# A change to a kernel

A Trainium2 kernel in raw Bass. Each change is traced through the code before it is run; then its result is given, and at the end why.

## The inputs

From the reference program:

~~~python
kernel_name = 'mk_seq_postln_d1_jaxref_r4_a902ff'
_drawn_inputs = setup_inputs
def setup_inputs(seed: int=0):
    np.random.seed(seed)
    _w = jnp.asarray
    def _L0_attn_setup():
        import jax, jax.numpy as jnp
        import numpy as np
        DIM = 256
        N_HEADS = 16
        HEAD_DIM = DIM // N_HEADS
        SCALE = HEAD_DIM ** (-0.5)
        key = jax.random.key(seed)
        k1, k2, k3 = jax.random.split(key, 3)
        x = jax.random.normal(k1, (4, 512, DIM), dtype=jnp.float32)
        w_qkv = jax.random.normal(k2, (DIM, 3 * DIM), dtype=jnp.float32) * DIM ** (-0.5)
        w_proj = jax.random.normal(k3, (DIM, DIM), dtype=jnp.float32) * DIM ** (-0.5)
        b_proj = jnp.zeros((DIM,), dtype=jnp.float32)
        return {'x': x, 'w_qkv': w_qkv, 'w_proj': w_proj, 'b_proj': b_proj}
    _L0_attn_in = _L0_attn_setup()
    def _L0_ffn_setup():
        import jax, jax.numpy as jnp
        import numpy as np
        B, C, D = (2, 512, 256)
        I = 512
        E, K = (8, 2)
        CF = 1.25
        key = jax.random.key(seed)
        k1, k2, k3, k4 = jax.random.split(key, 4)
        scale = 0.02
        return {'hidden_states': jax.random.normal(k1, (B, C, D), jnp.float32), 'Wg': jax.random.normal(k2, (E, D), jnp.float32) * scale, 'W1': jax.random.normal(k3, (E, D, 2 * I), jnp.float32) * scale, 'W2': jax.random.normal(k4, (E, I, D), jnp.float32) * scale}
    _L0_ffn_in = _L0_ffn_setup()
    _d = {'L0_attn_x': _L0_attn_in['x'], 'L0_attn_w_qkv': _L0_attn_in['w_qkv'], 'L0_attn_w_proj': _L0_attn_in['w_proj'], 'L0_attn_b_proj': _L0_attn_in['b_proj'], 'L0_ffn_Wg': _L0_ffn_in['Wg'], 'L0_ffn_W1': _L0_ffn_in['W1'], 'L0_ffn_W2': _L0_ffn_in['W2']}
    _x0 = _d['L0_attn_x']
    _d['L0_attn_x'] = jax.random.normal(jax.random.fold_in(jax.random.key(seed), 1), (32, 512, 256), dtype=_x0.dtype)
    del _x0
    return _d
def setup_inputs(seed=0):
    import zlib
    import numpy as np
    out = dict(_drawn_inputs(seed))
    spreads = {'L0_attn_b_proj': (0.0, 0.1)}
    factors = {'L0_ffn_Wg': 3.652, 'L0_ffn_W1': 3.188, 'L0_ffn_W2': 3.181}
    for name, (base, spread) in spreads.items():
        noise = np.random.default_rng([zlib.crc32(name.encode()), seed]).standard_normal(out[name].shape)
        drawn = base * np.exp(spread * noise) if base else spread * noise
        out[name] = jnp.asarray(drawn.astype(out[name].dtype))
    for name, factor in factors.items():
        out[name] = (out[name] * factor).astype(out[name].dtype)
    return out
~~~

## The kernel

This version passes the check below. Parts that the changes do not touch are left out, as marked.

~~~python
import math
from contextlib import ExitStack
import concourse.bass as bass
from concourse import mybir
P = 128
TILES = 4
SEQ = P * TILES
DIM = 256
KT = DIM // P
HEADS = 16
HD = DIM // HEADS
GROUPS = 4
HG = HEADS // GROUPS
GP = HG * HD
TERMS = 3
STACK = TERMS * HD
AUG = 2
HALF = P // 2
PAIRS = HG // 2
UNITS = HG * TILES
# ... lines 21 to 23 left out
EXPERTS = 8
# ... lines 25 to 27 left out
SCALE = HD ** -0.5
# ... lines 29 to 31 left out
COL = 32
# ... lines 33 to 40 left out
ORDER = [
    [0, 1, "xT", 2, "pv", 3],
# ... lines 43 to 66 left out
OFFSETS = {"xT": 1, "qk": 1, "v": 1, "turn": -1, "oT": -1, "proj": -1, "peak": 0,
           "x1T": -2, "logit": -2, "logitT": -2, "place": -2}
OFFSET = {n: OFFSETS[n.rstrip("0123")] for n in NAMES}
OFFSET["turn0"], OFFSET["peak3"] = 0, -1
HALVED = ("xT", "x1T", "oT", "qk", "v")
# ... lines 72 to 77 left out
BANKS = 7
# ... lines 79 to 94 left out
def wait_emptied(engine, s_free, by_and_value):
    by, value = by_and_value
    wait(engine, s_free[by], value)
class Iteration:
# ... lines 99 to 105 left out
    def on(self, offset):
        return not self.known or 0 <= self.b + offset < self.n_seq
    def counted(self, last, shift, items, offset):
        total = 0
        for c in range(-1, self.b + shift + 1):
            for item in items:
                total += 0 <= c + offset(item) < self.n_seq
                if c == self.b + shift and item == last:
# ... lines 114 to 117 left out
    def emptied(self, name, shift=0, piece=-1):
        last = pieces_of(name)[piece]
        by = int(last in BY_DVE)
        return by, self.counted(last, shift, BY_DVE if by else BY_ACT, lambda piece: OFFSET[piece[0]])
# ... lines 122 to 125 left out
    def before(self, turn):
        i, ago = PLACE[turn] - BANKS, 0
        while True:
# ... lines 129 to 133 left out
            off = 0 if kind == "rows" else OFFSET[which[0]] if kind == "round" else cols_of(which // UNITS)[1]
            if self.on(off - ago):
# ... lines 136 to 161 left out
class Plan:
# ... lines 163 to 172 left out
    def rows(self, engine, n):
        last = self.blank if n < self.whole else 2 * self.blank + 1
        return engine.value_load(self.numbers[0:1, 0, n:n + 1], min_val=0, max_val=last)
# ... lines 176 to 181 left out
def attention(nc, x, w_qkv, w_proj, b_proj, w_gate, x1_dram, table, stacks, probs, weights, plan):
# ... lines 183 to 189 left out
    with ExitStack() as ctx:
# ... lines 191 to 196 left out
        ps = [psum(f"ps{i}", [P, SEQ]) for i in range(BANKS)]
        ps_pv = psum("ps_pv", [P, SEQ])
        ident = sb("ident", [P, P])
        before = sb("before", [P, P], BF16)
# ... lines 201 to 210 left out
        gate_rows = sb("gate_rows", [EXPERTS, DIM])
        gate_t = sb("gate_t", [P, KT, COL])
# ... lines 213 to 215 left out
        x_t = sb("x_t", [P, KT, SEQ])
        x_t_hi = sb("x_t_hi", [P, KT, SEQ], F32R)
        x_t_lo = sb("x_t_lo", [P, KT, SEQ], F32R)
        qk = [sb(f"qk{i}", [P, 2, SEQ]) for i in range(2)]
        v_part = sb("v_part", [P, SEQ])
        qk_hi = [sb(f"qk_hi{i}", [P, 4, SEQ], F32R) for i in range(2)]
        qk_lo = [sb(f"qk_lo{i}", [P, 4, SEQ], F32R) for i in range(2)]
        v = [sb(f"v{i}", [P, TILES, HEADS, HD + 1]) for i in range(2)]
# ... lines 224 to 246 left out
        count = sb("count", [P, TILES, EXPERTS])
        row_count = sb("row_count", [P, EXPERTS], BF16)
        carry = sb("carry", [P, EXPERTS], BF16)
# ... lines 250 to 264 left out
        s_zero = sem("s_zero")
        s_pad = sem("s_pad")
        s_weights = sem("s_weights")
        s_wqk = sem("s_wqk")
        s_blank = sem("s_blank")
        s_gate = sem("s_gate")
# ... lines 271 to 284 left out
        s_free = [sem("s_free_act"), sem("s_free_dve")]
        s_xhi, s_xlo = sem("s_xhi"), sem("s_xlo")
        s_hi, s_lo = sem("s_hi"), sem("s_lo")
        s_qk, s_v = sem("s_qk"), sem("s_v")
# ... lines 289 to 304 left out
        def _(sp):
            sp.dma_start(xs[0][:].rearrange("p t c -> p (t c)"), x_rows[0]).then_inc(s_x[0], 16)
            sp.dma_start(w_in[:], w_qkv.rearrange("(k p) n -> p k n", p=P)).then_inc(s_weights, 16)
            sp.dma_start(w_out[:], w_proj.rearrange("(k p) n -> p k n", p=P)).then_inc(s_weights, 16)
            sp.dma_start(gate_rows[:], w_gate).then_inc(s_weights, 16)
            sp.dma_start(bias[:], b_proj.rearrange("(a n) -> a n", a=1).to_broadcast([P, DIM])).then_inc(s_weights, 16)
            sp.dma_start(xs[1][:].rearrange("p t c -> p (t c)"), x_rows[1]).then_inc(s_x[1], 16)
            def body(it):
                b = it.b
                for s in range(4):
                    g, off = (s + 1) % 4, 0 if s < 3 else 1
                    if it.on(off):
                        wait(sp, s_cols, (b + (off - 1)) * 64 + (UNITS * (g + 1)))
                        settle(sp, s_waited_sp)
                        sp.wait_ge(s_lo, (b + off) * 4 + 4)
                        if it.known and b + off == 0:
                            sp.wait_ge(s_pad, 2 * g + 2)
                        par = (it.odd + off) % 2
                        m, first = g // 2, GP * (g % 2)
                        hi, lo = qk_hi[par], qk_lo[par]
                        for half_ in range(2):
                            part = slice(first + half_ * (GP // 2), first + (half_ + 1) * (GP // 2))
                            for r, (a, c) in enumerate([(hi, hi), (lo, hi), (hi, lo)]):
                                rows = slice(HALF * half_ + HD * r, HALF * half_ + HD * (r + 1))
                                sp.dma_start(q_stack[g][rows].bitcast(F32), a[part, m, :].bitcast(F32)).then_inc(s_stack[g], 16)
                                sp.dma_start(k_stack[g][rows].bitcast(F32), c[part, 2 + m, :].bitcast(F32)).then_inc(s_stack[g], 16)
                    g, off = (s - 1) % 4, 0 if s > 0 else -1
                    if it.on(off):
                        wait_emptied(sp, s_free, it.emptied(f"peak{g}"))
# ... lines 334 to 337 left out
                    if s == 0 and it.on(-2):
# ... lines 339 to 341 left out
                    if s == 3 and it.on(2) and not (it.known and b < 0):
                        wait(sp, s_xb, b + 1)
                        settle(sp, s_waited_sp)
                        if it.on(0):
                            sp.wait_ge(s_full, it.full("xT", -1))
# ... lines 347 to 364 left out
        def _(pool):
            pool.memset(ident[:], 0.0).then_inc(s_const, 1)
# ... lines 367 to 374 left out
            pool.wait_ge(s_const, 6)
            pool.affine_select(out=ident[:], in_=ident[:], compare_op=ALU.not_equal, fill=1.0, base=0,
                               pattern=[[-1, P]], channel_multiplier=1).then_inc(s_const, 1)
            pool.affine_select(out=before[:], in_=before[:], compare_op=ALU.is_gt, fill=0.0, base=0,
                               pattern=[[1, P]], channel_multiplier=-1).then_inc(s_const, 1)
            pool.wait_ge(s_blank, 1)
            pool.memset(blank[:].bitcast(U32)[:, :, C_ID:C_ID + 1], FAR).then_inc(s_blank, 1)
            for g in range(GROUPS):
                for half_ in range(2):
                    rows = slice(HALF * half_ + 32, HALF * half_ + HALF)
                    if g + half_ == 0:
                        pool.wait_ge(s_blank, 2)
                    else:
                        pool.wait_ge(s_pad, 2 * g + half_)
                    pool.memset(k_stack[g][rows].bitcast(F32), 1.0).then_inc(s_pad, 1)
            pool.wait_ge(s_pad, 2 * GROUPS)
            pool.iota(steps[:], [[SEQ, per]], base=0, channel_multiplier=0,
                      allow_small_or_imprecise_dtypes=True).then_inc(s_plan, 1)
            pool.wait_ge(s_plan, 1)
            pool.iota(chunk_no[:], [[1, plan.n_chunks]], base=0, channel_multiplier=0,
                      allow_small_or_imprecise_dtypes=True).then_inc(s_plan, 1)
            pool.wait_ge(s_plan, 2)
            pool.iota(half_no[:], [[1, plan.n_halves]], base=0, channel_multiplier=0,
                      allow_small_or_imprecise_dtypes=True).then_inc(s_plan, 1)
            pool.wait_ge(s_plan, 3)
            pool.wait_ge(s_weights, 64)
            def body(it):
                b = it.b
                def add_values(n):
                    wait_emptied(pool, s_free, it.emptied(f"v{n}"))
# ... lines 405 to 411 stand in the diff
                        pool.wait_ge(s_xhi, (b + 1) * KT + (n + 1))
                        pool.tensor_tensor(x_t_lo[:, n, :], x_t[:, n, :], x_t_hi[:, n, :].bitcast(F32),
                                           ALU.subtract).then_inc(s_xlo, 1)
                    par = (it.odd + 1) % 2
                    for n in range(4):
                        wait_emptied(pool, s_free, it.emptied(f"qk{n}"))
                        pool.tensor_tensor(qk[n % 2][:, 0], qk[n % 2][:, 0], qk[n % 2][:, 1], ALU.add).then_inc(s_qk, 1)
                        pool.wait_ge(s_qk, (b + 1) * 4 + (n + 1))
                        pool.tensor_copy(qk_hi[par][:, n, :], qk[n % 2][:, 0]).then_inc(s_hi, 1)
                        pool.wait_ge(s_hi, (b + 1) * 4 + (n + 1))
                        pool.tensor_tensor(qk_lo[par][:, n, :], qk[n % 2][:, 0], qk_hi[par][:, n, :].bitcast(F32),
                                           ALU.subtract).then_inc(s_lo, 1)
                if it.on(1):
                    add_values(0)
                if it.on(-2):
                    pool.wait_ge(s_slot, b - 1)
                    pool.wait_ge(s_fill, (b - 1) * (16 * EXPERTS) if it.filling else 16 * EXPERTS * per)
                    settle(pool, s_waited_pool)
                    for k in range(TOPK):
                        for t in range(TILES):
                            c = k * TILES + t
                            pool.indirect_dma_start(
                                table, bass.IndirectOffsetOnAxis(ap=slot[:, c:c + 1], axis=0), row[it.odd][:, t, :], None,
                                bounds_check=EXPERTS * cap - 1, oob_is_err=False).then_inc(s_scatter, 16)
                if it.on(-1):
                    pool.wait_ge(s_bn, 8 * b)
                    settle(pool, s_waited_pool)
                    pool.tensor_scalar(var_eps[:], mv[:, :, 1], EPS, None, ALU.add).then_inc(s_pool, 1)
                    pool.wait_ge(s_pool, 2 * b - 1)
                    pool.tensor_tensor(rstd[:], var_eps[:], half[:], ALU.pow).then_inc(s_pool, 1)
                    pool.wait_ge(s_pool, 2 * b)
                    wait(pool, s_scatter, (b - 2) * (16 * TOPK * TILES))
                    wait(pool, s_y, (b - 2) * 16)
                    settle(pool, s_waited_pool)
                    for t in range(0 if it.known and b == n_seq else TILES):
                        pool.tensor_scalar(row[1 - it.odd][:, t, 0:DIM], y[:, t, :], mv[:, t, 0:1], rstd[:, t:t + 1],
                                           ALU.subtract, ALU.mult).then_inc(s_x1, 1)
                if it.on(1):
                    add_values(1)
                if it.on(1):
                    pool.wait_ge(s_x[1 - it.odd], it.pairs(1))
                    if it.on(-1):
                        wait_emptied(pool, s_free, it.emptied("proj1"))
                    pool.tensor_tensor(xb[(it.odd + 1) % 2][:], xs[1 - it.odd][:],
                                       bias[:].rearrange("p (a c) -> p a c", a=1).to_broadcast([P, TILES, DIM]),
                                       ALU.add).then_inc(s_xb, 1)
            iterations(pool, n_seq, body, per)
# ... lines 459 to 473 stand in the diff
                    wait(pe, s_max, (it.b - ago) * ALL + (which + 1))
                elif kind == "cols":
                    g, off = cols_of(which // UNITS)
                    wait(pe, s_exp, (it.b + (off - ago)) * ALL + (UNITS * g + which % UNITS + 1))
                elif kind == "round":
                    wait_emptied(pe, s_free, it.emptied(which[0], -ago, which[1]))
            def round_(it, name):
                b = it.b
                banks = [ps[it.bank(("round", piece))] for piece in pieces_of(name)]
                ps_m = banks[0]
                for piece in pieces_of(name):
                    wait_bank(it, ("round", piece))
                kind, n = name.rstrip("0123"), int(name[-1]) if name[-1].isdigit() else 0
                def result_of(earlier, shift=0):
                    wait_emptied(pe, s_free, it.emptied(earlier, shift))
                def turn_halves(tiles):
                    for i, tile in enumerate(tiles):
                        for a, bank in enumerate(banks):
                            part = slice(a * HALF, (a + 1) * HALF)
                            last = pe.transpose(bank[0:tile.shape[1], i * HALF:(i + 1) * HALF], tile[part],
                                                ident[part, part])
                    return last
                if kind == "peak":
                    pe.wait_ge(s_parts, (b + OFFSET[name]) * GROUPS + (n + 1))
                    last = pe.transpose(ps_m[0:2 * UNITS, 0:P], peak_parts[n % 2][:].bitcast(F32), ident[:])
                elif kind == "xT":
                    pe.wait_ge(s_x[1 - it.odd], it.pairs(1))
# ... lines 501 to 506 stand in the diff
                            for a, bank in enumerate(banks):
                                part = slice(a * HALF, (a + 1) * HALF)
                                last = pe.matmul(bank[:], w[part, k, n, :], tok[part, k, :], start=k + p == 0,
                                                 stop=(k, p) == (KT - 1, 2))
                elif kind == "v":
                    if n == 0:
                        pe.wait_ge(s_xlo, (b + 1) * KT + KT)
                    for t in range(2):
                        tok = slice((2 * n + t) * P, (2 * n + t + 1) * P)
                        for k in range(KT):
                            for p, (xt, w) in enumerate([(x_t_hi, w_v_hi), (x_t_hi, w_v_lo), (x_t_lo, w_v_hi)]):
                                for a, bank in enumerate(banks):
                                    part = slice(a * HALF, (a + 1) * HALF)
                                    last = pe.matmul(bank[:, t * DIM:(t + 1) * DIM], xt[part, k, tok], w[part, k, :],
                                                     start=k + p == 0, stop=(k, p) == (KT - 1, 2))
                elif kind == "turn":
                    pe.wait_ge(s_pvout, (b + OFFSET[name]) * GROUPS + (n + 1))
                    for t in range(TILES):
                        last = pe.transpose(ps_m[:, t * P:(t + 1) * P], pv[:, t * P:(t + 1) * P], ident[:])
                elif kind == "oT":
                    pe.wait_ge(s_o, (b + OFFSET["oT"]) * GROUPS + GROUPS)
                    last = turn_halves([o[:, t, k * P:(k + 1) * P] for k in range(KT) for t in range(TILES)])
                elif kind == "proj":
                    if n == 0:
                        result_of("oT")
                    for t in range(2):
                        tok = slice((2 * n + t) * P, (2 * n + t + 1) * P)
                        for k in range(KT):
                            last = pe.matmul(ps_m[:, t * DIM:(t + 1) * DIM], o_t[:, k, tok], w_out[:, k, :],
                                             start=k == 0, stop=k == KT - 1)
                elif kind == "x1T":
                    pe.wait_ge(s_x1, (b - 1) * TILES)
                    last = turn_halves([row[it.odd][:, t, k * P:(k + 1) * P] for k in range(KT) for t in range(TILES)])
                elif kind == "logit":
                    result_of("x1T")
                    for h in range(2):
                        for k in range(KT):
                            c = COL * (KT * h + k)
                            last = pe.matmul(ps_m[c:c + COL, 0:2 * P].rearrange("p (c q) -> p c q", c=2), gate_t[:, k, :],
                                             x1_t[:, k, :].rearrange("p (c h q) -> p h c q", c=2, h=2)[:, h],
                                             start=True, stop=True)
                elif kind == "logitT":
                    result_of("logit")
                    for c in range(2):
                        last = pe.transpose(ps_m[:, c * P:(c + 1) * P], logit_t[:, c * P:(c + 1) * P], ident[:])
                else:
                    pe.wait_ge(s_route, (b - 2) * ROUTE + COUNTED)
                    pe.matmul(ps_m[:, 0:EXPERTS], before[:], row_count[:], start=True, stop=False)
                    last = pe.matmul(ps_m[:, 0:EXPERTS], ones[:], carry[:], start=False, stop=True)
                last.then_inc(s_full, 1)
            def body(it):
                b = it.b
                def pair(s, j):
                    n = s * UNITS + j
                    if it.on(0):
                        if j == 0:
                            pe.wait_ge(s_stack[s], (b + 1) * (16 * 4 * TERMS))
                        wait_bank(it, ("rows", n))
                        half_, h, t = rows_unit(j)
                        part = slice(HALF * half_, HALF * half_ + STACK)
                        pe.matmul(ps[it.bank(("rows", n))][:], q_stack[s][part, h, t * P:(t + 1) * P],
                                  k_stack[s][part, h, :], start=True, stop=True).then_inc(s_rows, 1)
                    g, off = cols_of(s)
                    if it.on(off):
                        if j == 0:
                            pe.wait_ge(s_aug[g], (b + (off + 1)) * 32)
                        wait_bank(it, ("cols", n))
                        t, h, half_ = j // HG, j % HG // 2, j % 2
                        part = slice(HALF * half_, HALF * half_ + STACK + AUG)
                        pe.matmul(ps[it.bank(("cols", n))][:], k_stack[g][part, h, t * P:(t + 1) * P],
                                  q_stack[g][part, h, :], start=True, stop=True).then_inc(s_cols, 1)
                def values(c):
                    s, t = c // TILES, c % TILES - 1
                    g, off = cols_of(s if t >= 0 else s - 1) if s or t >= 0 else (1, -1)
                    t %= TILES
                    if it.on(off):
# ... lines 583 to 588 stand in the diff
                        for h in range(HG):
                            last = pe.matmul(ps_pv[32 * h:32 * h + HD + 1, :], v[par][:, t, HG * g + h, :],
                                             probs[:, (HG * t + h) % RING, :], start=t == 0, stop=t == TILES - 1)
                        last.then_inc(s_pv, 1)
                for kind, where, which in STEPS:
                    if kind == "pair":
                        pair(where, which)
                    elif kind == "values":
                        values(where)
                    elif it.on(OFFSET[which]):
                        round_(it, which)
            iterations(pe, n_seq, body)
            pe.wait_ge(s_pvout, n_seq * GROUPS)
            pe.wait_ge(s_route, (n_seq - 1) * ROUTE + COUNTED + 3)
            pe.matmul(ps_pv[:, 0:EXPERTS], ones[:], carry[:], start=True, stop=True).then_inc(s_total, 1)
        @block.scalar
        def _(act):
            def body(it):
                b = it.b
                def copy_out(out, in_):
                    act.copy(out, in_).then_inc(s_free[0], 1)
                def by_half(x_t, a):
                    return x_t[:].rearrange("p k (t a q) -> p a (k t) q", a=2, q=HALF)[:, a]
                def empty(name):
                    banks = [ps[it.bank(("round", piece))] for piece in pieces_of(name)]
                    kind, n = name.rstrip("0123"), int(name[-1]) if name[-1].isdigit() else 0
                    if kind == "peak":
                        beta = b + OFFSET[name]
                        if n >= 2:
                            act.wait_ge(s_aug[n - 2], (beta + 1) * 32)
                        else:
                            wait(act, s_aug[n + 2], beta * 32)
                    elif kind == "xT":
                        wait(act, s_xlo, b * KT + KT)
                    elif kind == "v":
                        wait(act, s_v, (b + 1) * 2 + n)
                    elif kind == "qk":
                        wait(act, s_lo, (b + 1) * 4 + (n - 1))
# ... lines 627 to 631 left out
                    elif kind == "qk":
                        for a in range(2):
                            copy_out(qk[n % 2][:, a], banks[a][:])
                    elif kind == "v":
                        copy_out(v[(it.odd + 1) % 2][:, 2 * n:2 * n + 2, :, 0:HD],
# ... lines 637 to 642 left out
                    else:
                        for a in range(2):
                            copy_out(by_half({"xT": x_t, "x1T": x1_t, "oT": o_t}[kind], a),
                                     banks[a][:].rearrange("p (i q) -> p i q", q=HALF))
                def exponential(s, j):
                    g, off = cols_of(s)
                    if it.on(off):
                        if j % HG == 0:
                            wait(act, s_pv, (b + off) * 16 + (4 * g + j // HG - 1))
                        act.wait_ge(s_cols, (b + off) * 64 + (16 * g + j + 1))
                        act.activation(probs[:, j % RING, :], ps[it.bank(("cols", s * UNITS + j))][:], ACT.Exp,
                                       scale=SCALE).then_inc(s_exp, 1)
                def values_out(s):
                    g, off = cols_of(s - 1) if s else (1, -1)
                    if it.on(off):
                        act.wait_ge(s_pv, (b + off) * 16 + (4 * g + 4))
                        before_ = {0: ("turn0", -1), 1: ("turn1", 0), 2: ("turn2", 0), 3: ("turn3", 0)}[s]
                        if (b + off) * 4 + g > 0:
                            act.wait_ge(s_full, it.full(*before_))
                        act.copy(pv[:], ps_pv[:]).then_inc(s_pvout, 1)
                for kind, where, which in STEPS:
                    if kind == "pair":
                        exponential(where, which)
                        if where == 2 and which == 4 and it.on(-2):
                            act.wait_ge(s_route, (b - 2) * ROUTE + LED)
                            act.activation(e_lead[:], lead[:], ACT.Exp).then_inc(s_lead, 1)
                    elif kind == "round":
                        if pieces_of(which)[0] in BY_ACT and it.on(OFFSET[which]):
                            empty(which)
                    elif where % TILES == 0:
                        values_out(where // TILES)
            iterations(act, n_seq, body)
        @block.vector
        def _(dve):
            dve.memset(gate_t[:], 0.0).then_inc(s_zero, 1)
            dve.wait_ge(s_weights, 64)
            def split_weights(part):
                for m in range(4):
                    for g in range(2):
                        for k in range(KT):
                            raw = w_in[:, k, m * P + g * GP:m * P + (g + 1) * GP].rearrange("p (h a r) -> p a r h",
                                                                                            h=PAIRS, a=2)
                            cols = slice(g * GP, (g + 1) * GP)
                            part(*[w[:, k, m, cols].rearrange("p (a r h) -> p a r h", a=2, h=PAIRS)
                                   for w in (w_qk_hi, w_qk_lo)], raw)
                return part(w_v_hi[:], w_v_lo[:], w_in[:, :, 2 * DIM:])
            split_weights(lambda hi, lo, raw: dve.tensor_copy(hi, raw)).then_inc(s_wqk, 1)
# ... lines 690 to 704 stand in the diff
                    dve.wait_ge(s_full, it.full(name))
                def turn(name, g):
                    beta = b + OFFSET[name]
                    dve.wait_ge(s_free[0], it.emptied(name)[1])
                    dve.reciprocal(rsum[:], pv_t[:].rearrange("p (u d) -> p u d", d=32)[:, :, HD]).then_inc(s_rsum, 1)
                    dve.wait_ge(s_rsum, beta * GROUPS + (g + 1))
                    dve.tensor_tensor(
                        o[:, :, g * GP:(g + 1) * GP].rearrange("p t (h d) -> p t h d", h=HG),
                        pv_t[:].rearrange("p (t h d) -> p t h d", t=TILES, h=HG)[:, :, :, 0:HD],
                        rsum[:].rearrange("p (t h a) -> p t h a", t=TILES, a=1).to_broadcast([P, TILES, HG, HD]),
                        ALU.mult).then_inc(s_o, 1)
                def project(n):
                    beta = b - 1
                    full(f"proj{n}")
                    bank = it.bank(("round", (f"proj{n}", 0)))
                    tt = slice(2 * n, 2 * n + 2)
                    if n == 0:
                        wait(dve, s_x1, beta * TILES)
                    dve.tensor_tensor(y[:, tt, :], ps[bank][:].rearrange("p (t c) -> p t c", t=2),
                                      xb[(it.odd + 1) % 2][:, tt, :], ALU.add).then_inc(s_free[1], 1)
                def statistics(n):
                    wait_emptied(dve, s_free, it.emptied(f"proj{n}"))
                    for t in (2 * n, 2 * n + 1):
                        dve.bn_stats(stats[:, t, :], y[:, t, :]).then_inc(s_bn, 1)
                def aggregates(n):
                    dve.wait_ge(s_bn, (b - 1) * 8 + (4 * n + 2))
                    settle(dve, s_waited_dve)
                    for t in (2 * n, 2 * n + 1):
                        dve.bn_aggr(mv[:, t, :], stats[:, t, :]).then_inc(s_bn, 1)
                link_no = [0]
# ... lines 735 to 739 left out
                def route_top():
                    full("logitT")
                    bank = it.bank(("round", ("logitT", 0)))
                    halves = ps[bank][:, 0:2 * P].rearrange("p (t k e) -> p t e k", t=TILES, k=KT)
                    dve.tensor_reduce(logit[:], halves[:, :, 0:EXPERTS, :], AX.X, ALU.add).then_inc(s_free[1], 1)
                    wait_emptied(dve, s_free, it.emptied("logitT"))
# ... lines 746 to 762 left out
                def route_both():
                    linked()
                    link(dve.tensor_tensor(both[:], hot[:, 0:TILES, :], hot[:, TILES:, :], ALU.add))
                def route_count(t):
                    linked()
                    link(dve.tensor_tensor(count[:, t, :], count[:, t - 1, :], both[:, t - 1, :], ALU.add))
                def route_total():
                    linked()
                    link(dve.tensor_tensor(row_count[:], count[:, TILES - 1, :], both[:, TILES - 1, :], ALU.add))
                    link(dve.tensor_tensor(lead[:], top[:, :, 1], top[:, :, 0], ALU.subtract))
                def route_place():
                    full("place")
                    bank = it.bank(("round", ("place", 0)))
                    base = ps[bank][:, 0:EXPERTS].rearrange("p (a e) -> p a e", a=1).to_broadcast([P, TILES, EXPERTS])
                    dve.tensor_tensor(pos_all[:], count[:], base, ALU.add).then_inc(s_free[1], 1)
                    link(dve.tensor_tensor(carry[:], carry[:], row_count[:], ALU.add))
                def route_own():
                    wait_emptied(dve, s_free, it.emptied("place"))
# ... lines 781 to 783 left out
                def route_pos():
                    linked()
                    link(dve.tensor_reduce(pos[:], hot_pos[:], AX.X, ALU.add))
                def route_slots():
                    linked()
                    link(dve.tensor_scalar(over[:], pos[:], float(cap), float(FAR), ALU.is_ge, ALU.mult))
                    link(dve.scalar_tensor_tensor(slot_f[:], chosen[:].rearrange("p k t -> p (k t)"), float(cap),
                                                  pos[:], ALU.mult, ALU.add))
                def route_sum():
# ... lines 793 to 795 left out
                    link(dve.tensor_tensor(slot[:], slot_f[:], over[:], ALU.add))
                def route_gates(n):
                    if n == 0:
                        dve.wait_ge(s_lead, b - 1)
                        link(dve.tensor_scalar(e_sum[:], e_lead[:], 1.0, None, ALU.add))
# ... lines 801 to 806 left out
                    else:
                        link(dve.tensor_tensor(row[it.odd][:, :, C_DIFF], g0[:], row[it.odd][:, :, C_G1], ALU.subtract))
                        dve.tensor_copy(row[it.odd][:, :, C_E0], chosen[:, 0, :])
                        link(dve.tensor_copy(row[it.odd][:].bitcast(U32)[:, :, C_ID], token[:]))
                        linked()
                        dve.tensor_scalar(token[:], token[:], float(SEQ), None, ALU.add).then_inc(s_slot, 1)
                norm = {(3, 4): (statistics, 0), (3, 5): (aggregates, 0),
                        (3, 8): (statistics, 1), (3, 9): (aggregates, 1)}
                route = {(1, 9): (route_experts,), (1, 10): (route_chosen,), (1, 11): (route_hot,),
                         (1, 12): (route_both,), (1, 13): (route_count, 1), (1, 14): (route_count, 2),
                         (1, 15): (route_count, 3), (2, 1): (route_total,), (2, 9): (route_own,), (2, 10): (route_pos,),
                         (2, 11): (route_slots,), (2, 12): (route_sum,), (2, 13): (route_gates, 0),
                         (2, 14): (route_gates, 1), (2, 15): (route_gates, 2), (3, 1): (route_gates, 3)}
                def reduction(s, j):
                    if it.on(0):
                        n = s * UNITS + j
                        dve.wait_ge(s_rows, b * ALL + (n + 1))
                        if j == 0:
                            wait(dve, s_parts, b * GROUPS + (s - 1))
                        half_, h, t = rows_unit(j)
                        u = (half_ * PAIRS + h) * TILES + t
                        dve.tensor_reduce(peak[s % 2][:, u:u + 1], ps[it.bank(("rows", n))][:], AX.X, ALU.max,
                                          negate=True).then_inc(s_max, 1)
                def peaks(s, part):
                    g, off = (s - 1) % 4, 0 if s > 0 else -1
                    if it.on(off):
                        parts = peak_parts[g % 2][:].rearrange("p (a r u) -> p a r u", a=2, r=AUG)
                        heads = peak[g % 2][:].rearrange("p (a u) -> p a u", a=2)
                        if part == 0:
                            if (b + off, g) >= (0, 2):
                                dve.wait_ge(s_full, it.full(f"peak{(g - 2) % 4}", -1 if g in (0, 3) else 0))
                            dve.wait_ge(s_max, b * ALL + s * UNITS)
                            dve.tensor_copy(parts[:, :, 0], heads).then_inc(s_phi, 1)
                        else:
# ... lines 841 to 846 stand in the diff
                            route[where, which][0](*route[where, which][1:])
                        reduction(where, which)
                        if which in (1, 2):
                            peaks(where, which - 1)
                        if which == 11 and it.on(-1 if where < 3 else 0):
                            turn(f"turn{(where + 1) % 4}", (where + 1) % 4)
                        if (where, which) in norm and it.on(-1):
                            norm[where, which][0](norm[where, which][1])
                    elif kind == "round" and it.on(OFFSET[which]):
                        if which.startswith("proj"):
                            project(int(which[-1]))
                        elif which == "logitT":
                            route_top()
                        elif which == "place":
                            route_place()
                if it.known and b == n_seq:
                    dve.wait_ge(s_pool, 2 * b)
                    dve.wait_ge(s_scatter, (b - 2) * (16 * TOPK * TILES))
                    dve.wait_ge(s_y, (b - 2) * 16)
                    for t in range(TILES):
                        dve.tensor_scalar(row[1 - it.odd][:, t, 0:DIM], y[:, t, :], mv[:, t, 0:1], rstd[:, t:t + 1],
                                          ALU.subtract, ALU.mult).then_inc(s_x1, 1)
            iterations(dve, n_seq, body)
            def planned(ins):
                ins.then_inc(s_plan, 1)
                step[0] += 1
            def then():
                dve.wait_ge(s_plan, step[0])
            def spread(x, n):
                return x.rearrange("p (a m) -> p a m", a=1).to_broadcast([P, n, x.shape[-1]])
# ... lines 877 to 907 left out
            planned(dve.tensor_scalar(total, ps_pv[:, 0:EXPERTS], float(cap), None, ALU.min))
# ... lines 909 to 911 left out
            planned(dve.tensor_reduce(own_steps, reached, AX.X, ALU.add))
            then()
            planned(dve.tensor_scalar(total, total, SEQ / -2.0, None, ALU.add))
# ... lines 915 to 917 left out
            planned(dve.tensor_reduce(own_chunks, reached, AX.X, ALU.add))
            then()
            planned(dve.tensor_tensor(small, own_steps, own_chunks, ALU.subtract))
# ... lines 921 to 924 left out
            planned(dve.scalar_tensor_tensor(small_at, number[:], float(per), own_chunks, ALU.mult, ALU.add))
            then()
            planned(dve.tensor_reduce(ends, upto, AX.X, ALU.add))
# ... lines 928 to 930 left out
            planned(dve.tensor_reduce(chunk_e, ended, AX.X, ALU.add))
# ... lines 932 to 937 left out
            planned(dve.scalar_tensor_tensor(place, chunk_e, float(per), chunk_no[:], ALU.mult, ALU.add))
            then()
            planned(dve.tensor_tensor(place, place, start, ALU.subtract))
            then()
            planned(dve.tensor_scalar(place, place, float(plan.blank), None, ALU.min))
            planned(dve.tensor_scalar(rank[:, 0:1], ends[:, EXPERTS - 1:EXPERTS], float(-W), 0.0, ALU.add, ALU.max))
            then()
            dve.tensor_copy(plan.numbers[:, 0, 0:W], place[:, 0:W]).then_inc(s_planned, 1)
            planned(dve.tensor_scalar(small_e[:, 0:1], rank[:, 0:1], 2.0, -1.0, ALU.mult, ALU.add))
            then()
            planned(dve.tensor_scalar(rank, half_no[:], small_e[:, 0:1], None, ALU.subtract))
# ... lines 949 to 953 left out
            planned(dve.tensor_reduce(is_small, chosen_small, AX.X, ALU.add))
            planned(dve.tensor_tensor(by_small, chosen_small, spread(small_at, H), ALU.mult))
            then()
            planned(dve.tensor_reduce(small_place, by_small, AX.X, ALU.add))
# ... lines 958 to 960 left out
            planned(dve.tensor_reduce(small_e, by_small, AX.X, ALU.add))
            planned(dve.tensor_scalar(is_small, is_small, -1.0, 1.0, ALU.mult, ALU.add))
            then()
            for i in range(H):
                c = slice(W + i // 2, W + i // 2 + 1)
                planned(dve.tensor_scalar(half_place[:, i:i + 1], place[:, c], 2.0, float(i % 2), ALU.mult, ALU.add))
# ... lines 967 to 971 left out
            planned(dve.scalar_tensor_tensor(half_place, small_place, 2.0, half_place, ALU.mult, ALU.add))
            planned(dve.tensor_tensor(plan.expert[:, W:], rank, small_e, ALU.add))
# ... lines 974 to 976 left out
def experts(nc, table, weights, plan, x1_dram):
# ... lines 978 to 984 left out
    with ExitStack() as ctx:
# ... lines 986 to 1006 left out
        gate = [sb(f"gate{i}", [P, TILES]) for i in range(2)]
# ... lines 1008 to 1013 left out
        s_xhi = sem("s_xhi")
        s_xlo = sem("s_xlo")
# ... lines 1016 to 1061 left out
        def _(pool):
            for n in range(n_units):
                pool.wait_ge(s_scaled, scaled_before(n + 1))
                wait(pool, s_add, added_before(n))
                for t in range(plan.tiles(n)):
                    pool.indirect_dma_start(
                        x1_dram, bass.IndirectOffsetOnAxis(ap=token[n % 2][:, t:t + 1], axis=0), out[n % 2][:, t, :], None,
                        bounds_check=n_tokens - 1, oob_is_err=False, compute_op=ALU.add).then_inc(s_add, 16)
        @block.tensor
        def _(pe):
            def hidden(n, f):
                wait(pe, s_mul, n * FT + (f - 1))
                for part in range(2):
                    w_cols = slice(part * FF + f * P, part * FF + (f + 1) * P)
                    i = 0
                    for k in range(KT):
                        for w, xx in ((w1_hi, x_hi), (w1_lo, x_hi), (w1_hi, x_lo)):
                            last = pe.matmul(ps_hid[f % 2][:, part, 0:cols(n)], w[n % 2][k][:, w_cols],
                                             xx[n % 2][:, k, 0:cols(n)], start=i == 0, stop=i == 3 * KT - 1)
                            i += 1
                last.then_inc(s_hid, 1)
            def output(n):
# ... lines 1084 to 1086 left out
                for t in range(plan.tiles(n)):
                    i = 0
                    for f in range(FT):
                        for hh, w in ((h_hi, w2_hi), (h_hi, w2_lo), (h_lo, w2_hi)):
                            last = pe.matmul(ps_out[:, t, :], hh[n % 2][:, f, t * P:(t + 1) * P], w[n % 2][:, f, :],
                                             start=i == 0, stop=i == 3 * FT - 1)
                            i += 1
                last.then_inc(s_out, 1)
            for n in range(n_units):
                pe.wait_ge(s_w1, (n + 1) * KT)
                pe.wait_ge(s_xlo, n * KT + KT)
# ... lines 1098 to 1105 left out
        def _(act):
            def high_x(n):
                for k in range(KT):
                    act.wait_ge(s_turn, n * KT + (k + 1))
                    act.copy(x_hi[n % 2][:, k, 0:cols(n)], turned[:, k, 0:cols(n)]).then_inc(s_xhi, 1)
# ... lines 1111 to 1124 left out
            def scale(n):
# ... lines 1126 to 1128 left out
                for t in range(plan.tiles(n)):
                    act.activation(out[n % 2][:, t, :], ps_out[:, t, :], ACT.Copy,
                                   scale=gate[n % 2][:, t:t + 1]).then_inc(s_scaled, 1)
# ... lines 1132 to 1155 left out
        def _(dve):
            def turn(n):
                dve.wait_ge(s_rows[n % RING_X], (n // RING_X + 1) * ROWS_LOADED)
                wait(dve, s_xlo, n * KT)
# ... lines 1160 to 1162 left out
            def low_x(n):
                for k in range(KT):
                    dve.wait_ge(s_xhi, n * KT + (k + 1))
                    dve.tensor_tensor(x_lo[n % 2][:, k, 0:cols(n)], turned[:, k, 0:cols(n)],
                                      x_hi[n % 2][:, k, 0:cols(n)].bitcast(F32), ALU.subtract).then_inc(s_xlo, 1)
            def low_w1(n, k):
                dve.wait_ge(s_whi1, n * KT + (k + 1))
                dve.tensor_tensor(w1_lo[n % 2][k], raw1[n % 2][:, k], w1_hi[n % 2][k].bitcast(F32), ALU.subtract).then_inc(s_w1, 1)
            def low_w2(n):
                dve.wait_ge(s_whi2, n + 1)
                dve.tensor_tensor(w2_lo[n % 2], raw2, w2_hi[n % 2].bitcast(F32), ALU.subtract).then_inc(s_w2, 1)
# ... lines 1174 to 1178 left out
            def low_h(n, f):
                dve.wait_ge(s_hhi, n * FT + (f + 1))
                dve.tensor_tensor(h_lo[n % 2][:, f, 0:cols(n)], hid[f % 2][:, 0:cols(n)],
                                  h_hi[n % 2][:, f, 0:cols(n)].bitcast(F32), ALU.subtract).then_inc(s_hlo, 1)
            def meta(n):
# ... lines 1184 to 1190 left out
                dve.tensor_tensor(gate[n % 2][:, t], gate_part[:, t], r[:, t, C_G1 - DIM], ALU.add)
# ... lines 1192 to 1215 left out
def final_norm(nc, y_dram, out_dram):
# ... lines 1217 to 1220 left out
    with ExitStack() as ctx:
# ... lines 1222 to 1266 left out
        def _(pool):
            pool.memset(half[:], -0.5).then_inc(s_half, 1)
            pool.wait_ge(s_half, 1)
            def body(i, r, q):
# ... lines 1271 to 1273 left out
                pool.tensor_scalar(var_eps[r][:], mv[r][:, :, 1], EPS, None, ALU.add).then_inc(s_eps, 1)
# ... lines 1275 to 1278 left out
        def _(dve):
# ... lines 1280 to 1287 left out
            def normalise(i, r, q):
                dve.wait_ge(s_rstd, i + 1)
                wait(dve, s_store[r], q * 16)
                for t in range(TILES):
                    dve.tensor_scalar(z[r][:, t, :], y[r][:, t, :], mv[r][:, t, 0:1], rstd[r][:, t:t + 1],
                                      ALU.subtract, ALU.mult).then_inc(s_norm, 1)
# ... lines 1294 to 1336 left out
~~~

## The check

Each version is built for the chip and then run in the instruction-level simulator with its race detector on. The run must end, and the outputs must be finite and agree with the reference within bounds. A version can fail by a data race, a semaphore race, a deadlock, NaN or inf, wrong values, a read of memory that it has not written, or a refusal by the build. The simulator fills memory that was never written with NaN and refuses most reads of bytes that still belong to an earlier tile.

## Change 1, to the kernel above

~~~diff
--- before.py
+++ after.py
@@ -405,7 +405,7 @@
                     values = v[(it.odd + 1) % 2][:, 2 * n:2 * n + 2, :, 0:HD]
                     pool.tensor_tensor(values, values, v_part[:].rearrange("p (t h d) -> p t h d", t=2, h=HEADS),
                                        ALU.add).then_inc(s_v, 1)
-                if it.on(1):
+                if it.on(1) and b >= 0:
                     for n in range(KT):
                         wait_emptied(pool, s_free, it.emptied("xT"))
                         pool.tensor_copy(x_t_hi[:, n, :], x_t[:, n, :]).then_inc(s_xhi, 1)
@@ -459,15 +459,7 @@
             pool.wait_ge(s_scatter, 16 * TOPK * TILES * n_seq)
         @block.tensor
         def _(pe):
-            pe.wait_ge(s_weights, 64)
             pe.wait_ge(s_const, 8)
-            for k in range(KT):
-                last = pe.transpose(ps[0][:, k * EXPERTS:(k + 1) * EXPERTS], gate_rows[:, k * P:(k + 1) * P],
-                                    ident[0:EXPERTS, 0:EXPERTS])
-            last.then_inc(s_gate, 1)
-            pe.wait_ge(s_gate, 2)
-            pe.wait_ge(s_wqk, 2)
-            pe.wait_ge(s_zero, 2)
             def wait_bank(it, turn):
                 kind, which, ago = it.before(turn)
                 if kind == "rows":
@@ -501,6 +493,13 @@
                     last = turn_halves([xs[1 - it.odd][:, t, k * P:(k + 1) * P] for k in range(KT) for t in range(TILES)])
                 elif kind == "qk":
                     if n == 0:
+                        if b < 0:
+                            pe.wait_ge(s_weights, 64)
+                            for k in range(KT):
+                                gate = pe.transpose(ps_pv[:, k * EXPERTS:(k + 1) * EXPERTS],
+                                                    gate_rows[:, k * P:(k + 1) * P], ident[0:EXPERTS, 0:EXPERTS])
+                            gate.then_inc(s_gate, 1)
+                            pe.wait_ge(s_wqk, 2)
                         pe.wait_ge(s_xlo, (b + 1) * KT + KT)
                     for k in range(KT):
                         for p, (w, tok) in enumerate([(w_qk_hi, x_t_hi), (w_qk_hi, x_t_lo), (w_qk_lo, x_t_hi)]):
@@ -583,6 +582,8 @@
                         if t == 0:
                             wait(pe, s_pvout, (b + off) * GROUPS + g)
                             if g == 0:
+                                if b + off == 0:
+                                    pe.wait_ge(s_zero, 2)
                                 pe.wait_ge(s_v, (b + off) * 2 + 2)
                         pe.wait_ge(s_exp, (b + off) * 64 + (16 * g + HG * (t + 1)))
                         par = (it.odd + off) % 2
@@ -690,15 +691,17 @@
             dve.wait_ge(s_wqk, 1)
             split_weights(lambda hi, lo, raw: dve.tensor_tensor(lo, raw, hi.bitcast(F32),
                                                                 ALU.subtract)).then_inc(s_wqk, 1)
-            dve.wait_ge(s_gate, 1)
-            dve.wait_ge(s_zero, 1)
-            dve.tensor_copy(gate_t[:, :, 0:EXPERTS],
-                            ps[0][:, 0:KT * EXPERTS].rearrange("p (k e) -> p k e", k=KT)).then_inc(s_gate, 1)
-            for i in range(2):
-                dve.memset(v[i][:, :, :, HD:HD + 1], 1.0)
-            dve.memset(ps_pv[:], 0.0)
-            dve.memset(carry[:], 0.0)
-            dve.memset(count[:, 0, :], 0.0).then_inc(s_zero, 1)
+            def dve_constants():
+                dve.wait_ge(s_gate, 1)
+                dve.wait_ge(s_zero, 1)
+                dve.tensor_copy(gate_t[:, :, 0:EXPERTS],
+                                ps_pv[:, 0:KT * EXPERTS].rearrange("p (k e) -> p k e", k=KT)).then_inc(s_gate, 1)
+                dve.wait_ge(s_gate, 2)
+                for i in range(2):
+                    dve.memset(v[i][:, :, :, HD:HD + 1], 1.0)
+                dve.memset(ps_pv[:], 0.0)
+                dve.memset(carry[:], 0.0)
+                dve.memset(count[:, 0, :], 0.0).then_inc(s_zero, 1)
             def body(it):
                 b = it.b
                 def full(name):
@@ -841,6 +844,22 @@
                             dve.wait_ge(s_phi, b * GROUPS + s)
                             dve.tensor_tensor(parts[:, :, 1], heads, parts[:, :, 0].bitcast(F32),
                                               ALU.subtract).then_inc(s_parts, 1)
+                if b < 0:
+                    for n in range(KT):
+                        wait_emptied(dve, s_free, it.emptied("xT"))
+                        dve.tensor_copy(x_t_hi[:, n, :], x_t[:, n, :]).then_inc(s_xhi, 1)
+                        dve.wait_ge(s_xhi, n + 1)
+                        dve.tensor_tensor(x_t_lo[:, n, :], x_t[:, n, :], x_t_hi[:, n, :].bitcast(F32),
+                                          ALU.subtract).then_inc(s_xlo, 1)
+                    dve_constants()
+                    for n in range(4):
+                        wait_emptied(dve, s_free, it.emptied(f"qk{n}"))
+                        dve.tensor_tensor(qk[n % 2][:, 0], qk[n % 2][:, 0], qk[n % 2][:, 1], ALU.add).then_inc(s_qk, 1)
+                        dve.wait_ge(s_qk, n + 1)
+                        dve.tensor_copy(qk_hi[0][:, n, :], qk[n % 2][:, 0]).then_inc(s_hi, 1)
+                        dve.wait_ge(s_hi, n + 1)
+                        dve.tensor_tensor(qk_lo[0][:, n, :], qk[n % 2][:, 0], qk_hi[0][:, n, :].bitcast(F32),
+                                          ALU.subtract).then_inc(s_lo, 1)
                 for kind, where, which in STEPS:
                     if kind == "pair":
                         if (where, which) in route and it.on(-2):
~~~

### Trace

1. The diff, hunk by hunk.
- Hunk 1 (Pool, line 408): `if it.on(1):` becomes `if it.on(1) and b >= 0:`. It touches the block that writes `x_t_hi`, `x_t_lo`, `qk`, `qk_hi`, `qk_lo` and increments `s_xhi`, `s_xlo`, `s_qk`, `s_hi`, `s_lo`.
- Hunk 2 (PE prologue): removes the waits on `s_weights`, `s_gate`, `s_wqk`, `s_zero` and the gate transposes into `ps[0]`. `s_const >= 8` stays.
- Hunk 3 (PE, round `qk0`): under `if b < 0`, adds the wait on `s_weights`, the gate transposes into `ps_pv[:, 0:16]`, an increment of `s_gate`, and the wait `s_wqk >= 2`.
- Hunk 4 (PE, `values`): adds `if b + off == 0: pe.wait_ge(s_zero, 2)`.
- Hunk 5 (DVE): the constants move into `dve_constants()`; the gate copy reads `ps_pv`; a wait `s_gate >= 2` is added.
- Hunk 6 (DVE body): under `if b < 0`, DVE does the x split, the constants and the qk split for sequence 0 into `qk_hi[0]`, `qk_lo[0]`.

2. The new conditions on `b`. The diff adds four Python tests: `b >= 0` on Pool, `b < 0` on PE and DVE, `b + off == 0` on PE. Is `b` a Python number each time `body` is traced? `Iteration.on` reads `return not self.known or 0 <= self.b + offset < self.n_seq`. So in an iteration with `known` false, if there is one, the comparison on `self.b` would be skipped by the short circuit. Every branch on the size of `b` in the printed engine bodies carries the guard: `if it.known and b + off == 0`, `not (it.known and b < 0)`, `if it.known and b == n_seq`. Such guards would serve a steady-state loop in which `b` is a run-time value; whether this kernel has one, the printed lines do not say.

3. Two printed lines disagree with that reading and need resolving. ACT has `if (b + off) * 4 + g > 0:` and DVE has `if (b + off, g) >= (0, 2):`, neither guarded by `it.known`, and the kernel passes with them. The first runs in every iteration where `it.on(off)` holds, so `>` on an expression of `b` yields a usable truth value in all of them. The tuple comparison first tests `b + off == 0` and then `b + off >= 0`, so `==` and `>=` also yield truth values. `counted` also uses `range(-1, self.b + shift + 1)`. These lines show that the three operators `==`, `>=`, `>` give an answer on `b` in the iterations where they run. In an iteration past the start the needed answers are `b + off == 0` false and `b + off >= 0` true, since the wait on `peak` rounds is required there. Hunks 1 and 4 use the same operators and get the same answers. Among the printed lines, only `b < 0` is a new operator in unguarded form. The definition of `Iteration.b` and `iterations` is left out, and the Trainium skill does not say how such a value compares.

4. Hunk 1, the skipped Pool work at b = -1. The indent places both `for n in range(KT)` and `for n in range(4)` under the changed `if`. Two increments each of `s_xhi`, `s_xlo` and four each of `s_qk`, `s_hi`, `s_lo` leave Pool; hunk 6 adds exactly 2, 2, 4, 4, 4. At b = 0 Pool waits `s_xhi >= 2 + n + 1` = 3, 4 and `s_qk >= 5..8`; at b = 30, `s_xhi` 63, 64. Parity at b = -1: `(it.odd + 1) % 2` = 0, matching `qk_hi[0]`. The totals agree.

5. Two engines now increment these semaphores: can Pool's first increment mix with DVE's? Pool's first `s_xhi` increment follows `emptied("xT")` of b = 0. ACT empties it after `wait(act, s_xlo, b * KT + KT)` = 2, which follows both DVE copies. For `s_qk`: Pool waits `emptied("qk0")` of b = 0; ACT there waits `s_lo >= 4 + (0 - 1)` = 3, so only three DVE rounds are covered by that line. ACT ran `empty("v0")` in between; the order list is left out. PE's stack rows at b = 0 wait `s_stack[0]`, issued by SP after `s_lo >= 4` at b = -1, s = 3, and `ORDER` begins `0, 1, "xT"`, so pair 0 precedes the b = 0 `xT` and `qk0` rounds on PE. That chain puts all four DVE rounds before ACT's copy of `qk0`. No mixing.

6. Hunk 2, removed waits. `xT` at b = -1 needs `ident` (`s_const >= 8`) and `s_x`; both remain. Weights: `s_weights >= 64` and `s_wqk >= 2` now stand in `qk0`. `v` rounds read `w_v_hi`, `w_v_lo`; if `v0` came before `qk0`, its wait `s_xlo >= 2` is met by DVE instructions issued after `split_weights`, on a queue the Trainium skill's "PSUM — Partial Sum Buffer" calls strict FIFO. Pool's order (qk, then `add_values(0)`) indicates `qk0` first. `gate_t` is first read by `logit` at b = 2, after `s_zero >= 2`, whose increment follows `s_gate >= 2`. Covered.

7. Deadlock at b = -1? PE: `xT`, then gate transposes (`s_gate` = 1), wait `s_wqk >= 2`, wait `s_xlo >= 2`. DVE: split, wait `emptied("xT")`, x split, wait `s_gate >= 1`. PE increments `s_gate` before waiting on `s_xlo`, so no cycle. Then DVE n = 0 waits ACT's `qk0`; ACT `qk2` waits `s_lo >= 1`, `qk3` waits 2; DVE supplies them in turn, as Pool did. Pool's `add_values` still runs at b = -1. The chain advances.

8. `ps_pv` accesses. PE transposes write columns 0:16 on 128 partitions; DVE reads after `s_gate >= 1`; `dve.memset(ps_pv[:], 0.0)` follows `s_gate >= 2`. PE's first `values` with `on(off)` true is g = 0, t = 0, b + off = 0, which waits `s_zero >= 2`. That increment sits on the last memset, as in the earlier arrangement. Those matmuls use `start=t == 0`, so bits left by the transposes are cleared; unwritten partitions hold the memset zeros when ACT copies `ps_pv`. `carry`, `count` are read by DVE from b = 2. ACT writes `v[0][..., 0:HD]` while DVE sets column HD: disjoint SBUF bytes.

9. Pool overwrites `x_t_hi` at b = 0 after DVE's reads of it: covered by the `s_xlo >= 2` chain of step 5. PE's reads at b = -1 precede its `xT` round. All new DVE operands are SBUF tiles from partition 0; DVE already writes F32R in `split_weights`.

10. Weighing. Counts, parity and orderings close on printed lines, and no certain fault was found. The riskiest new ordering is PE's first `values` write to `ps_pv` against DVE's memset, closed by `pe.wait_ge(s_zero, 2)`. The remaining exposure is the unguarded `b < 0`, decided by unprinted lines. The forecast is a pass.

Verdict before the run: it passes the check (chance of passing: 66 in 100).

### Result

The version passed the check.

## Why change 1 passed

A near version failed with a data race:

~~~text
RaceCondition: Single-core race (core 0)
READ(x_t) without proper synchronization with prior op WRITE(x_t) which is Activation instruction #2, but this READ is only synchronized with Activation instructions through #1.
Prior Instruction I-23765 : ACT TensorCopy out=[dt.float32@x_t_set+64:[[1024, 128], [128, 8], [1, 64]]] in=[dt.float32@ps0_set:[[512, 128], [1, 512]]]  update:S[s_free_act]++1
Current Instruction I-30769 : DVE TensorCopy wait:S[s_free_act]>=1 out=[dt.float32r@x_t_hi_set:[[1024, 128], [1, 512]]] in=[dt.float32@x_t_set:[[1024, 128], [1, 512]]]  update:S[s_xhi]++1
~~~

From that version to this one:

~~~diff
--- before.py
+++ after.py
@@ -847,5 +847,5 @@
                 if b < 0:
                     for n in range(KT):
-                        wait_emptied(dve, s_free, it.emptied("xT", 0, n))
+                        wait_emptied(dve, s_free, it.emptied("xT"))
                         dve.tensor_copy(x_t_hi[:, n, :], x_t[:, n, :]).then_inc(s_xhi, 1)
                         dve.wait_ge(s_xhi, n + 1)
~~~

The most fragile place is the new DVE block under `if b < 0:`, which reads `x_t` as ACT fills it. ACT empties round `xT` in two copies, `for a in range(2): copy_out(by_half(...), ...)`, and each increments `s_free[0]` once. `by_half` rearranges `"p k (t a q) -> p a (k t) q"`, so copy `a` writes one 64-column half of every 128-column tile, for both values of `k`. A read of `x_t[:, n, :]` therefore needs both copies, whatever `n` is. This rule comes from the code.

`wait_emptied(dve, s_free, it.emptied("xT"))` keeps it right: the default `piece=-1` selects the last piece, so DVE waits for `s_free_act` to reach 2 before the first copy.

The near version used `it.emptied("xT", 0, n)`, treating piece `n` as block `k = n`. At n = 0 the wait was `S[s_free_act]>=1`. The message names that pair: I-30769 reads `x_t` over `[1, 512]`, synchronized only through Activation instruction #1, while I-23765, instruction #2, writes `x_t_set+64` with pattern `[128, 8], [1, 64]`, the `a = 1` half. Four of its eight runs lie in block k = 0.

In the kernel before the change, Pool's read is protected by the same default-piece wait. The pass is a simulator result; the chip was not run.

The trace in hindsight. The forecast was right. Steps 4, 5, 7 and 8 decided it: the counts 2, 2, 4, 4, 4 and the wait chains recount correctly. One sentence of step 2 is false: not every branch on the size of `b` carries the `it.known` guard, since ACT's `if (b + off) * 4 + g > 0:` and DVE's `if (b + off, g) >= (0, 2):` have none, as step 3 itself notes. Step 9's claim that all new DVE operands are SBUF tiles leaves out the gate copy, which now reads `ps_pv` in PSUM.

The trace used `emptied("xT")` in step 7 only for progress and never checked that it covers both ACT halves of `x_t`, the line the near version broke. Step 10 named `ps_pv` as riskiest instead.

Steps 2 and 3 rested on the left-out `iterations`; the pass settles that unguarded `b < 0` builds and runs. Step 5 rested on `STEPS` and the cut `ORDER`. Steps 6 and 8 closed reads on queue order of DVE, which the Trainium skill's "PSUM — Partial Sum Buffer" calls strict FIFO; the simulator accepted them, the chip was not run.

To carry over. When a consumer of a tile moves to another engine, compare the producer's write pattern with the consumer's read slice: if the pieces are interleaved halves, as with `by_half`, every read that takes in both halves must be ordered after the last piece, not only after the piece that shares its loop index.
